# Building the flag lane masks on the Vector engine, interleaved with the sort masks, instead of on GpSimd

A Trainium2 kernel in raw Bass, reviewed for correctness before it was run.

## The reference

~~~python
import numpy as np
import jax
import jax.numpy as jnp
def _softmax(x, axis=-1):
    return jax.nn.softmax(x, axis=axis)
def _gelu(x):
    return jax.nn.gelu(x, approximate=True)
def _silu(x):
    return jax.nn.silu(x)
def _sigmoid(x):
    return jax.nn.sigmoid(x)
def _layernorm(x, axis=-1, eps=1e-05):
    m = jnp.mean(x, axis=axis, keepdims=True)
    v = jnp.var(x, axis=axis, keepdims=True)
    return (x - m) / jnp.sqrt(v + eps)
def _scatter_add(tgt, idx, src, axis=0):
    return tgt.at[idx].add(src)
def _segment_sum(src, seg, n):
    return jax.ops.segment_sum(src, seg, n)
kernel_name = 'mk_gnn_resnorm_d1_gnn_r64_507f1e'
def setup_inputs(seed: int=0):
    np.random.seed(seed)
    _w = jnp.asarray
    def _rec_inputs():
        import jax
        import jax.numpy as jnp
        _gk = jax.random.key(seed)
        x = -0.0003713 + 1 * jax.random.normal(jax.random.fold_in(_gk, 1), (50000, 256), jnp.float32)
        src = jax.random.randint(jax.random.fold_in(_gk, 2), (12500,), 0, 50000, jnp.int32)
        dst = jnp.minimum((50000 * jax.random.uniform(jax.random.fold_in(_gk, 3), (12500,)) ** 2.0).astype(jnp.int32), 49999)
        _o = jnp.argsort(dst, stable=True)
        src = src[_o]
        dst = dst[_o]
        edge_type_8 = jax.random.randint(jax.random.fold_in(_gk, 12), (12500,), 0, 8, jnp.int32)
        return (x, src, dst, edge_type_8)
    x, src, dst, edge_type_8 = _rec_inputs()
    def _L0_gnn_setup():
        import jax, jax.numpy as jnp
        import numpy as np
        N_NODES = 50000
        N_EDGES = 12500
        IN_FEAT = 256
        OUT_FEAT = 256
        NUM_RELS = 8
        ALPHA = 0.5
        key = jax.random.key(seed)
        k1, k2, k3, k4, k5, k6 = jax.random.split(key, 6)
        x = jax.random.normal(k1, (N_NODES, IN_FEAT), dtype=jnp.float32)
        edge_index = jax.random.randint(k2, (2, N_EDGES), 0, N_NODES, dtype=jnp.int64)
        edge_type = jax.random.randint(k3, (N_EDGES,), 0, NUM_RELS, dtype=jnp.int64)
        gain = float(np.sqrt(2.0))
        lim_w = gain * float(np.sqrt(6.0 / (IN_FEAT + OUT_FEAT)))
        weight = jax.random.uniform(k4, (NUM_RELS, IN_FEAT, OUT_FEAT), dtype=jnp.float32, minval=-lim_w, maxval=lim_w)
        loop_weight = jax.random.uniform(k5, (IN_FEAT, OUT_FEAT), dtype=jnp.float32, minval=-lim_w, maxval=lim_w)
        h_bias = jnp.zeros((OUT_FEAT,), dtype=jnp.float32)
        return {'edge_index': edge_index, 'x': x, 'edge_type': edge_type, 'weight': weight, 'h_bias': h_bias, 'loop_weight': loop_weight}
    _L0_gnn_all = _L0_gnn_setup()
    _L0_gnn_in = {k: v for k, v in _L0_gnn_all.items() if k in ('weight', 'h_bias', 'loop_weight')}
    del _L0_gnn_all
    return {'x': x, 'src': src, 'dst': dst, 'edge_type_8': edge_type_8, 'L0_gnn_weight': _L0_gnn_in['weight'], 'L0_gnn_h_bias': _L0_gnn_in['h_bias'], 'L0_gnn_loop_weight': _L0_gnn_in['loop_weight']}
def reference(x, src, dst, edge_type_8, L0_gnn_weight, L0_gnn_h_bias, L0_gnn_loop_weight):
    import jax
    import jax.numpy as jnp
    def _L0_gnn_ref(edge_index, x, edge_type, weight, h_bias, loop_weight):
        import jax, jax.numpy as jnp
        import numpy as np
        N_NODES = 50000
        N_EDGES = 12500
        IN_FEAT = 256
        OUT_FEAT = 256
        NUM_RELS = 8
        ALPHA = 0.5
        num_nodes = x.shape[0]
        src, dst = (edge_index[0], edge_index[1])
        hx = jnp.einsum('ni,rio->rno', x, weight)
        msg = hx[edge_type, src]
        agg = jax.ops.segment_sum(msg, dst, num_segments=num_nodes)
        node_repr = agg * jnp.asarray(ALPHA, x.dtype) ** 0.5
        node_repr = node_repr + h_bias
        loop_message = x @ loop_weight
        node_repr = node_repr + loop_message * jnp.asarray(1.0 - ALPHA, x.dtype) ** 0.5
        return node_repr
    edge_index = jnp.stack([src, dst])
    x = _layernorm(x + _L0_gnn_ref(edge_index, x, edge_type_8, L0_gnn_weight, L0_gnn_h_bias, L0_gnn_loop_weight), axis=-1)
    return x
_drawn_inputs = setup_inputs
def setup_inputs(seed=0):
    import zlib
    import numpy as np
    out = dict(_drawn_inputs(seed))
    spreads = {'L0_gnn_h_bias': (0.0, 0.1)}
    factors = {}
    for name, (base, spread) in spreads.items():
        noise = np.random.default_rng([zlib.crc32(name.encode()), seed]).standard_normal(out[name].shape)
        drawn = base * np.exp(spread * noise) if base else spread * noise
        out[name] = jnp.asarray(drawn.astype(out[name].dtype))
    for name, factor in factors.items():
        out[name] = (out[name] * factor).astype(out[name].dtype)
    return out
~~~

## The kernel before

This version passed the check below.

Parts that the change does not touch are left out, as marked.

~~~python
from contextlib import ExitStack
import numpy as np
import concourse.bass as bass
from concourse import mybir
ALU = mybir.AluOpType
ACT = mybir.ActivationFunctionType
F32 = mybir.dt.float32
F32R = mybir.dt.float32r
F16 = mybir.dt.float16
I32 = mybir.dt.int32
AX_X = mybir.AxisListType.X
P = 128
SKIP = 1 << 20
EPS = 1e-5
RUN = P - 1
XT_RING = 4
Y_RING = 6
BLOCK_RING = 4
ROWS_RING = 6
OUT_RING = 3
FIX_RING = 16
WINDOW_RING = 8
GROUP = 7
HOLD = 8
PAUSE = 8
TAIL = 8
STORE_LATE = 6
# ... lines 28 to 51 left out
def gnn_layernorm_kernel(nc, x, src, dst, rel, weight, bias, loop_weight, out):
    N, D = x.shape
    E = src.shape[0]
    R = weight.shape[0]
    KT = D // P
    C = float(np.float32(0.5) ** np.float32(0.5))
    EC = -(-E // P)
    EROWS, EREST = E // EC, E % EC
    MT = (E + R * (P - 1)) // P
    MPAIRS = -(-MT // 2)
    MTP = 2 * MPAIRS
    FT = -(-E // RUN)
    FTP = FT + FT % 2
    GROUPS = EC // GROUP
    assert GROUPS * GROUP == EC
    BROWS = 4 * P
    BLOCKS = -(-N // BROWS)
    LAST_P = (N - (BLOCKS - 1) * BROWS) // 4
    assert (BLOCKS - 1) * BROWS + 4 * LAST_P == N and KT == 2
    MAIN = 2 * BLOCKS
    COLS = 4 * BLOCKS
    slots = schedule(MAIN, MPAIRS, FT)
    PAIRS = MAIN + MPAIRS
# ... lines 75 to 79 left out
    HELD = HOLD // 2
    LISTS_AT = HOLD + 4
    LISTS_DONE = LISTS_AT + 6
    FGROUPS = -(-FT // 4)
# ... lines 84 to 95 left out
    WINDOWS = 10
    CHUNKS = FTP // WINDOWS
    assert CHUNKS * WINDOWS == FTP and CHUNKS % 2 == 0 and WINDOWS <= 4 * BLOCK_RING
    UNIT = 8
    UNITS = -(-FTP // UNIT)
    KEYS = 1 + UNITS * UNIT * RUN + 1
    MROWS = FTP * RUN + 1
    AHEAD = 12
# ... lines 104 to 106 left out
    EARLY = FT - 5
    EARLY_STEP = BROWS * (blocks_for(EARLY - 1) - blocks_for(AHEAD - 1)) // (EARLY - AHEAD)
    EARLY_ROW = min(BROWS * blocks_for(i) - EARLY_STEP * i for i in range(EARLY))
    message_rows = nc.dram_tensor("message_rows", (MROWS, D), F32).ap()
    padded_dst = nc.dram_tensor("padded_dst", (KEYS,), I32).ap()
    with ExitStack() as ctx:
        def sb(name, shape, dt):
            return ctx.enter_context(nc.sbuf_tensor(name, shape, dt))
        def sem(name):
            return ctx.enter_context(nc.semaphore(name))
# ... lines 117 to 169 left out
        FIELDS = 3
        lane_of = keys[:, :, :, :].rearrange("p a b d -> p (a b d)")[:, 0:GROUP * P].bitcast(F16).rearrange("p (c l) -> p c l", l=P)
        sort_space = gathered[:, :, :].rearrange("p a d -> p (a d)").bitcast(F16)
        tile_of = sort_space[:, 0:2 * GROUP * FIELDS * MTP].rearrange("p (c v m) -> p c v m", v=FIELDS, m=MTP)
        one_tile = sort_space[:, 2 * GROUP * FIELDS * MTP:2 * GROUP * (FIELDS + 1) * MTP].rearrange("p (c m) -> p c m", m=MTP)
        column_of = sb("column_of", [P, 2 * GROUP, COLS + 2], F16)
        xt_full = message_out[:, :, :].rearrange("p (a t) d -> p a (t d)", t=2)
        lo_of = y_fix[:, :, :].rearrange("p a d -> p (a d)")[:, 0:32 * P].bitcast(F16).rearrange("p (c l) -> p c l", l=P)
# ... lines 178 to 186 left out
        rel_i, src_i, dst_i, pos_i, hi_i, lo_i, e1_i, node_i, node_hi_i, src_high, edge_low, edge_high, src_low = (scratch(EC, I32) for _ in range(13))
        rel_f, pos_f, e1_f, dead, node_lo, node_hi = (scratch(EC) for _ in range(6))
        lane_h, tile_h = (scratch(EC // 2).bitcast(F16) for _ in range(2))
        fields = scratch(FIELDS * EC // 2).bitcast(F16).rearrange("p (c v) -> p c v", v=FIELDS)
# ... lines 191 to 195 left out
        iota_f = scratch(P)
        lane_iota = scratch(P // 2).bitcast(F16)
        column_i = scratch(COLS + 2, I32)
        column_f = scratch(COLS + 2)
# ... lines 200 to 207 left out
        xt_ps = [ctx.enter_context(nc.psum_tensor(f"xt_ps{i}", [P, 2 * D], F32)) for i in range(2)]
        y_ps = [ctx.enter_context(nc.psum_tensor(f"y_ps{i}", [P, 2 * D], F32)) for i in range(Y_RING)]
# ... lines 210 to 222 left out
        counts_summed = sem("counts_summed")
        nodes_ready = sem("nodes_ready")
        lo_built = sem("lo_built")
        columns_built = sem("columns_built")
        flag_grouped = sem("flag_grouped")
# ... lines 228 to 311 left out
        def block_rows(table, b):
            return table[b * BROWS:b * BROWS + 4 * block_parts(b), :].rearrange("(p t) d -> p t d", t=4)
        def lane_mask(c):
            if c < 64:
                return lo_of[:, c, :]
            return lo_of_more[:, c - 64, :] if c < 96 else lo_of_last[:, c - 96, :]
        def group_columns(k):
            return [(k * GROUP + i, (k % 2) * GROUP + i) for i in range(GROUP)]
        def message_tiles(j):
            return [t for t in range(2) if 2 * j + t < MT]
# ... lines 322 to 339 left out
        PART = R * KT * D // 8
        WINDOWS_AT = g_at[MPAIRS - 1] + 6
# ... lines 342 to 345 left out
        def startup(step_f, step_s, step_m, late):
            sorts = 0
            for k in range(GROUPS):
                step_f(k)
                while sorts < GROUPS and 2.5 + 4 * sorts < 4.9 * (k - 3):
                    step_s(sorts)
                    sorts += 1
                if 0 <= k - late - 2 < HOLD:
                    step_m(k - late - 2)
            for k in range(sorts, GROUPS):
                step_s(k)
        def needs_repair(eng):
# ... lines 358 to 361 left out
        def _(sp):
# ... lines 363 to 388 left out
            pads = MROWS - (E + 1)
            assert pads % 2 == 0 and pads // 2 <= P
            sp.dma_start(message_rows[E + 1:MROWS, :].rearrange("(p t) d -> p (t d)", t=2), zero[0:pads // 2, :]).then_inc(pads_out, 16)
            sp.wait_ge(pads_out, 16 * (5 + (tail > whole)))
# ... lines 393 to 398 left out
            for s in range(len(slots) + STORE_LATE):
                kind, n, f = at_slot(s)
                if kind == "m" and n % 2 and n // 2 + BLOCK_RING < BLOCKS:
                    sp.wait_ge(turned, s + 1)
                    load_block(n // 2 + BLOCK_RING)
                if 2 * HOLD - 2 <= s < 3 * HOLD - 2 and s % 2 == 0:
                    store_block((s - 2 * HOLD + 2) // 2)
                if s - STORE_LATE in block_end and s - STORE_LATE >= HOLD:
                    store_block(block_end[s - STORE_LATE])
                if s == HOLD:
                    sp.wait_ge(group_sorted, GROUPS)
                    sp.dma_start(key_i[0:FTP, :], windows).then_inc(keys_in, 16)
                    sp.dma_start(next_i[0:FTP, :], after).then_inc(keys_in, 16)
# ... lines 412 to 418 left out
                if f is not None:
                    if f + 6 < FT:
                        wait(sp, f_product, f - 1)
                        load_window(f + 6)
                    if f % UNIT == UNIT - 1 and f // UNIT + 2 < UNITS:
                        sp.wait_ge(same_built, f + 1)
                        load_keys(f // UNIT + 2)
# ... lines 426 to 428 left out
            with sp.If(needs_repair(sp)):
                sp.wait_ge(repair_open, 1)
                with sp.Fori(0, FTP) as i:
# ... lines 432 to 434 left out
                    with sp.Fori(0, CHUNKS // 2) as c:
                        for half in range(2):
                            sp.wait_ge(chunk_used, i * CHUNKS + c * 2 + half + 1)
                            past(sp, sp_past)
                            sp.dma_start(message_chunk[half][:, 0:WINDOWS, :],
                                         message_windows[bass.ds((c * 2 + half) * WINDOWS, WINDOWS), :, :].rearrange("j p d -> p j d")).then_inc(chunk_loaded[half], 16)
        @block.gpsimd
        def _(pool):
            nc.gpsimd.memset(minus[:, :], -1).then_inc(pool_consts, 1)
            nc.gpsimd.memset(zero[:, :], 0.0).then_inc(pool_consts, 1)
            nc.gpsimd.iota(riota_i[:, :], [[1, R]], base=0, channel_multiplier=0).then_inc(pool_consts, 1)
            nc.gpsimd.iota(iota_i[:, :], [[1, P]], base=0, channel_multiplier=0).then_inc(pool_consts, 1)
            nc.gpsimd.iota(e1_i[:, :], [[1, EC]], base=1, channel_multiplier=EC).then_inc(pool_consts, 1)
            nc.gpsimd.iota(column_i[:, :], [[1, COLS + 2]], base=-1, channel_multiplier=0).then_inc(pool_consts, 1)
            nc.gpsimd.memset(ones[:, :], 1.0).then_inc(pool_consts, 1)
            nc.gpsimd.memset(ident[:, :], 0.0).then_inc(pool_consts, 1)
            nc.gpsimd.memset(eps[:, :], EPS).then_inc(pool_consts, 1)
            pool.wait_ge(pool_consts, 9)
            nc.gpsimd.affine_select(out=ident[:, :], in_=ident[:, :], compare_op=ALU.not_equal, fill=1.0, base=0,
                                    pattern=[[-1, P]], channel_multiplier=1).then_inc(pool_consts, 1)
            nc.gpsimd.affine_select(out=upper[:, :], in_=ones[:, :], compare_op=ALU.is_gt, fill=0.0, base=0,
                                    pattern=[[1, P]], channel_multiplier=-1).then_inc(pool_consts, 1)
            nc.gpsimd.iota(early_bound_i[:, :], [[0, 1]], base=EARLY_ROW, channel_multiplier=EARLY_STEP).then_inc(bound_made, 1)
            pool.wait_ge(bound_made, 1)
            nc.gpsimd.tensor_copy(early_bound[:, :], early_bound_i[:, :]).then_inc(bound_made, 1)
            pool.wait_ge(bound_made, 2)
            nc.gpsimd.affine_select(out=early_bound[:, :], in_=early_bound[:, :], compare_op=ALU.is_gt, fill=float(SKIP), base=EARLY,
                                    pattern=[[0, 1]], channel_multiplier=-1).then_inc(bound_made, 1)
            def gather(j):
                for t in message_tiles(j):
                    c = 2 * j + t
                    nc.gpsimd.indirect_dma_start(gathered[:, c % (2 * ROWS_RING), :], None, x,
                                                 bass.IndirectOffsetOnAxis(ap=src_at[:, c:c + 1], axis=0),
                                                 bounds_check=N - 1, oob_is_err=False).then_inc(rows_gathered[j % ROWS_RING], 16)
            def scatter(j):
                for t in message_tiles(j):
                    c = 2 * j + t
                    nc.gpsimd.indirect_dma_start(message_rows, bass.IndirectOffsetOnAxis(ap=edge_at[:, c:c + 1], axis=0),
                                                 message_out[:, c % (2 * OUT_RING), :], None,
                                                 bounds_check=MROWS - 1, oob_is_err=False).then_inc(scattered[j % OUT_RING], 16)
            held = [0] * BLOCK_RING
            def wait_stored(blocks):
                for i in range(BLOCK_RING):
                    n = (blocks - 1 - i) // BLOCK_RING + 1
                    if n > held[i]:
                        pool.wait_ge(stored[i], 16 * n)
                        held[i] = n
            def gather_fix(i):
                blocks = blocks_for(i) if i < EARLY else BLOCKS
                rows = min(N, blocks * BROWS)
                wait_stored(blocks)
                nc.gpsimd.indirect_dma_start(y_fix[:, i % FIX_RING, :], None, out[0:rows, :],
                                             bass.IndirectOffsetOnAxis(ap=fix_at[:, i:i + 1], axis=0),
                                             bounds_check=rows - 1, oob_is_err=False).then_inc(fix_gathered[(i // 4) % 4], 16)
            def scatter_fix(i):
                nc.gpsimd.indirect_dma_start(out, bass.IndirectOffsetOnAxis(ap=fix_at[:, i:i + 1], axis=0),
                                             y_fix[:, i % FIX_RING, :], None,
                                             bounds_check=N - 1, oob_is_err=False).then_inc(fix_scattered[(i // 4) % 4], 16)
            pool.wait_ge(nodes_ready, 2)
            for k in range(GROUPS):
                for c in range(k * GROUP, (k + 1) * GROUP):
                    last = nc.gpsimd.tensor_scalar(lane_mask(c), lane_iota[:, :], node_lo[:, c:c + 1], None, ALU.is_equal)
                last.then_inc(lo_built, 1)
            pool.wait_ge(list_ready, 2)
            for j in range(ROWS_RING):
                gather(j)
            early_fix = 0
            for j in range(MPAIRS):
                if j + ROWS_RING < MPAIRS:
                    pool.wait_ge(turned, g_at[j] + 1)
                    gather(j + ROWS_RING)
                else:
                    if early_fix == 0:
                        pool.wait_ge(fix_lists_ready, 2)
                        pool.wait_ge(flags_ready, 2)
                    for i in range(early_fix, early_fix + 2):
                        gather_fix(i)
                    early_fix += 2
                pool.wait_ge(message_moved, j + 1)
                scatter(j)
            assert early_fix == AHEAD
            for n in range(FGROUPS):
                for i in group_tiles(n):
                    pool.wait_ge(f_normed, i + 1)
                    scatter_fix(i)
                for i in group_tiles(n + 3):
                    if i == 4 * (n + 3) and n >= 1:
                        pool.wait_ge(fix_scattered[(n - 1) % 4], fix_gathers(n - 1))
                    gather_fix(i)
            for n in range(FGROUPS - 4, FGROUPS):
                pool.wait_ge(fix_scattered[n % 4], fix_gathers(n))
            for j in range(MPAIRS - OUT_RING, MPAIRS):
                pool.wait_ge(scattered[j % OUT_RING], scatters_done(j))
            wait_stored(BLOCKS)
            with pool.If(needs_repair(pool)):
                pool.sem_inc(repair_open, 1)
                with pool.Fori(0, FTP) as i:
                    pool.wait_ge(rows_ready, i + 1)
                    past(pool, pool_past)
                    nc.gpsimd.indirect_dma_start(gathered[:, 0, :], None, x, bass.IndirectOffsetOnAxis(ap=rows_i[:, 0:1], axis=0),
                                                 bounds_check=N - 1, oob_is_err=False).then_inc(repair_gathered, 16)
                    pool.wait_ge(repair_result, i + 1)
                    past(pool, pool_past)
                    nc.gpsimd.indirect_dma_start(out, bass.IndirectOffsetOnAxis(ap=rows_i[:, 0:1], axis=0), repair_y, None,
                                                 bounds_check=N - 1, oob_is_err=False).then_inc(repair_written, 16)
                    pool.wait_ge(repair_written, 16 * i + 16)
                    pool.sem_inc(repair_done, 1)
        @block.vector
        def _(dve):
            steps = [0]
            def link(ins):
                steps[0] += 1
                ins.then_inc(dve_step, 1)
                dve.wait_ge(dve_step, steps[0])
            nc.vector.memset(rel_i[:, :], R).then_inc(dve_consts, 1)
            nc.vector.memset(src_i[:, :], 0).then_inc(dve_consts, 1)
            nc.vector.memset(dst_i[:, :], SKIP).then_inc(dve_consts, 1)
            nc.vector.memset(prior[:, :], 0.0).then_inc(dve_consts, 1)
            dve.wait_ge(pool_consts, 11)
            dve.wait_ge(dve_consts, 4)
            nc.vector.tensor_copy(riota[:, :], riota_i[:, :])
            nc.vector.tensor_copy(lane_iota[:, :], iota_i[:, :])
            nc.vector.tensor_copy(column_f[:, :], column_i[:, :])
            nc.vector.tensor_copy(e1_f[:, :], e1_i[:, :])
            nc.vector.tensor_scalar(edge_low[:, :], e1_i[:, :], 15, 6, ALU.bitwise_and, ALU.logical_shift_left)
            link(nc.vector.tensor_scalar(edge_high[:, :], e1_i[:, :], 4, None, ALU.logical_shift_right))
            nc.vector.tensor_copy(fields[:, :, 2], edge_high[:, :])
            nc.vector.tensor_scalar(dead[:, :], e1_f[:, :], E + 0.5, 512.0, ALU.is_gt, ALU.mult)
            dve.wait_ge(rel_in, 32)
            link(nc.vector.tensor_copy(rel_f[:, :], rel_i[:, :]))
            oh = onehot.rearrange("p (r c) -> p r c", r=R)
            rn = running.rearrange("p (r c) -> p r c", r=R)
            pl = placed.rearrange("p (r c) -> p r c", r=R)
            link(nc.vector.tensor_tensor(oh, rel_f.unsqueeze(1).broadcast_to([P, R, EC]), riota.unsqueeze(2).broadcast_to([P, R, EC]), ALU.is_equal))
            nc.vector.tensor_reduce(count[:, :], oh, AX_X, ALU.add).then_inc(counts_ready, 1)
            dve.wait_ge(dst_in, 32)
            nc.vector.tensor_scalar(lo_i[:, :], dst_i[:, :], 2, P - 1, ALU.logical_shift_right, ALU.bitwise_and)
            nc.vector.tensor_scalar(node_hi_i[:, :], dst_i[:, :], 9, 2, ALU.logical_shift_right, ALU.logical_shift_left)
            link(nc.vector.tensor_scalar(node_i[:, :], dst_i[:, :], 3, None, ALU.bitwise_and))
            link(nc.vector.tensor_tensor(node_hi[:, :], node_hi_i[:, :], node_i[:, :], ALU.add))
            nc.vector.tensor_copy(node_lo[:, :], lo_i[:, :]).then_inc(nodes_ready, 1)
            nc.vector.tensor_scalar(node_hi[:, :], node_hi[:, :], -1.0, 0.5, ALU.mult, ALU.add).then_inc(nodes_ready, 1)
            dve.wait_ge(nodes_ready, 2)
            link(nc.vector.tensor_tensor_scan(running[:, :], onehot[:, :], onehot[:, :], 0.0, ALU.add, ALU.max))
            nc.vector.tensor_copy(prior[:, 1:R], rn[:, 0:R - 1, EC - 1])
            dve.wait_ge(src_in, 32)
            nc.vector.tensor_scalar(src_low[:, :], src_i[:, :], 1023, None, ALU.bitwise_and)
            link(nc.vector.tensor_scalar(src_high[:, :], src_i[:, :], 10, None, ALU.logical_shift_right))
            nc.vector.tensor_copy(fields[:, :, 0], src_low[:, :])
            nc.vector.tensor_tensor(fields[:, :, 1], src_high[:, :], edge_low[:, :], ALU.add)
            dve.wait_ge(counts_summed, 1)
            link(nc.vector.tensor_scalar(tot_i[:, :], misc_ps[:, R:2 * R], float(P - 1), None, ALU.add))
            link(nc.vector.tensor_scalar(tiles_i[:, :], tot_i[:, :], 7, None, ALU.logical_shift_right))
            link(nc.vector.tensor_copy(tiles_f[:, :], tiles_i[:, :]))
            link(nc.vector.tensor_tensor_scan(incl[:, :], tiles_f[:, :], tiles_f[:, :], 0.0, ALU.add, ALU.max))
            link(nc.vector.tensor_tensor(start[:, :], incl[:, :], tiles_f[:, :], ALU.subtract))
            link(nc.vector.scalar_tensor_tensor(out=offset[:, :], in0=start[:, :], scalar=float(P), in1=prior[:, :], op0=ALU.mult, op1=ALU.subtract))
            link(nc.vector.scalar_tensor_tensor(out=count[:, :], in0=offset[:, :], scalar=-1.0, in1=misc_ps[:, 0:R], op0=ALU.add, op1=ALU.add))
            link(nc.vector.tensor_tensor(pl, rn, count.unsqueeze(2).broadcast_to([P, R, EC]), ALU.add))
            link(nc.vector.tensor_tensor(rn, pl, oh, ALU.mult))
            link(nc.vector.tensor_reduce(pos_f[:, :], running.rearrange("p (r c) -> p c r", r=R), AX_X, ALU.add))
            link(nc.vector.tensor_copy(pos_i[:, :], pos_f[:, :]))
            nc.vector.tensor_scalar(hi_i[:, :], pos_i[:, :], 7, None, ALU.logical_shift_right)
            link(nc.vector.tensor_scalar(lo_i[:, :], pos_i[:, :], P - 1, None, ALU.bitwise_and))
            nc.vector.tensor_copy(lane_h[:, :], lo_i[:, :])
            link(nc.vector.tensor_tensor(tile_h[:, :], hi_i[:, :], dead[:, :], ALU.add))
            def build_sort(k):
                cols = slice(k * GROUP, (k + 1) * GROUP)
                to = slice((k % 2) * GROUP, (k % 2 + 1) * GROUP)
                wait(dve, group_sorted, k - 1)
                nc.vector.tensor_tensor(one_tile[:, to, :], lane_iota[:, 0:MTP].unsqueeze(1).broadcast_to([P, GROUP, MTP]),
                                        tile_h[:, cols].unsqueeze(2).broadcast_to([P, GROUP, MTP]), ALU.is_equal).then_inc(tiles_marked, 1)
                nc.vector.tensor_tensor(lane_of[:, to, :], lane_iota[:, :].unsqueeze(1).broadcast_to([P, GROUP, P]),
                                        lane_h[:, cols].unsqueeze(2).broadcast_to([P, GROUP, P]), ALU.is_equal)
                dve.wait_ge(tiles_marked, k + 1)
                nc.vector.tensor_tensor(tile_of[:, to, :, :], one_tile[:, to, :].unsqueeze(2).broadcast_to([P, GROUP, FIELDS, MTP]),
                                        fields[:, cols, :].unsqueeze(3).broadcast_to([P, GROUP, FIELDS, MTP]), ALU.mult).then_inc(masks_sorted, 1)
            def prepare_weights():
                dve.wait_ge(loop_in, 16)
                dve.wait_ge(bias_in, 16)
                link(nc.vector.tensor_scalar(w_main[:, :], w_main[:, :], C, None, ALU.mult))
                for k in range(KT):
                    d = w_main[:, k * D + k * P:k * D + k * P + P]
                    link(nc.vector.tensor_tensor(d, d, ident[:, :], ALU.add))
                wm = w_main[:, :].rearrange("p (k n) -> p k n", k=KT)
                nc.vector.tensor_reduce(w_mean[:, 0:KT], wm, AX_X, ALU.add)
                link(nc.vector.tensor_reduce(w_mean[:, KT:KT + 1], bias_b[:, :], AX_X, ALU.add))
                link(nc.vector.tensor_scalar(w_mean[:, 0:KT + 1], w_mean[:, 0:KT + 1], 1.0 / D, None, ALU.mult))
                for k in range(KT):
                    d = w_main[:, k * D:(k + 1) * D]
                    nc.vector.tensor_scalar(d, d, w_mean[:, k:k + 1], None, ALU.subtract)
                nc.vector.tensor_copy(bias_rows[:, :], zero[:, :])
                nc.vector.tensor_copy(ones_r[:, :], ones[:, :])
                link(nc.vector.tensor_scalar(bias_b[:, :], bias_b[:, :], w_mean[:, KT:KT + 1], None, ALU.subtract))
                nc.vector.tensor_copy(bias_rows[0:1, :].rearrange("p (t d) -> p t d", t=2), bias_b[0:1, :].unsqueeze(1).broadcast_to([1, 2, D]))
                nc.vector.tensor_copy(bias_high[:, :], bias_b[:, :])
                link(nc.vector.tensor_copy(w_high[:, :], w_main[:, :]))
                nc.vector.tensor_tensor(bias_rows[32:33, :].rearrange("p (t d) -> p t d", t=2), bias_b[32:33, :].unsqueeze(1).broadcast_to([1, 2, D]),
                                        bias_high[32:33, :].bitcast(F32).unsqueeze(1).broadcast_to([1, 2, D]), ALU.subtract).then_inc(w_ready, 1)
                nc.vector.tensor_tensor(w_low[:, :], w_main[:, :], w_high[:, :].bitcast(F32), ALU.subtract).then_inc(w_ready, 1)
            for k in range(GROUPS):
                build_sort(k)
                if k == 1:
                    prepare_weights()
            nc.vector.tensor_copy(iota_f[:, :], iota_i[:, :])
            dve.wait_ge(group_sorted, GROUPS)
            link(nc.vector.tensor_copy(found[:, :], sorted_ps))
            nc.vector.tensor_scalar(found_high[:, :], found[:, MTP:2 * MTP], 63, 10, ALU.bitwise_and, ALU.logical_shift_left)
            nc.vector.tensor_scalar(found_low[:, :], found[:, MTP:2 * MTP], 6, None, ALU.logical_shift_right)
            link(nc.vector.tensor_scalar(found_edge[:, :], found[:, 2 * MTP:3 * MTP], 4, None, ALU.logical_shift_left))
            nc.vector.tensor_tensor(src_at[:, :], found_high[:, :], found[:, 0:MTP], ALU.add).then_inc(list_ready, 1)
            link(nc.vector.tensor_tensor(found_edge[:, :], found_edge[:, :], found_low[:, :], ALU.add))
            link(nc.vector.tensor_scalar(empty[:, :], found_edge[:, :], 0.0, float(SKIP), ALU.is_equal, ALU.mult))
            nc.vector.tensor_tensor(edge_at[:, :], found_edge[:, :], empty[:, :], ALU.add).then_inc(list_ready, 1)
            ge = rel_ge[0:1, :].rearrange("p (k r) -> p k r", r=R - 1)
            link(nc.vector.tensor_tensor(ge, iota_f[0:1, 0:MTP].unsqueeze(2).broadcast_to([1, MTP, R - 1]),
                                         start[0:1, 1:R].unsqueeze(1).broadcast_to([1, MTP, R - 1]), ALU.is_ge))
            link(nc.vector.tensor_reduce(rel_n[0:1, :], ge, AX_X, ALU.add))
            nc.vector.tensor_scalar(w_offset[:, :], rel_n[0:1, :], float(KT * D), None, ALU.mult).then_inc(offsets_ready, 1)
            for part in range(8):
                dve.wait_ge(rel_high, part + 1)
                at_part = slice(part * PART, (part + 1) * PART)
                nc.vector.tensor_tensor(w_rel_low[:, at_part], w_rel[:, at_part], w_rel_high[:, at_part].bitcast(F32), ALU.subtract).then_inc(rel_split, 1)
            def low(q):
                if q >= PAIRS or q < HOLD:
                    return
                dve.wait_ge(copied, q + 1)
                nc.vector.tensor_tensor(xt_low[:, q % XT_RING, :], xt_ps[q % 2][:, :], xt_high[:, q % XT_RING, :].bitcast(F32), ALU.subtract).then_inc(low_done, 1)
            def take_stats(m):
                b = m // 2
                wait(dve, moments, b - 3 - HELD)
                dve.wait_ge(product, m_at[m] + 1)
                for t in range(2):
                    last = nc.vector.bn_stats(stats[:, ln_slot(b), 2 * (m % 2) + t, :], product_tile(m_at[m], t))
                last.then_inc(stats_done, 1)
            def take_held_stats(m):
                dve.wait_ge(raw_moved, m + 1)
                for t in range(2):
                    last = nc.vector.bn_stats(stats[:, ln_slot(m // 2), 2 * (m % 2) + t, :], y_tile(m, t))
                last.then_inc(held_stats, 1)
            def aggregate(b):
                slot = ln_slot(b)
                dve.wait_ge(stats_done, 2 * (b - HELD) + 2)
                for i in range(4):
                    last = nc.vector.bn_aggr(mean_var[:, slot, i, :], stats[:, slot, i, :])
                last.then_inc(moments, 1)
                dve.wait_ge(moments, b - HELD + 1)
                nc.vector.tensor_tensor(masked[:, slot, :], mean_var[:, slot, :, 1], no_edge[:, 4 * b:4 * b + 4], ALU.mult).then_inc(masked_ready, 1)
            def aggregate_held(b):
                slot = ln_slot(b)
                dve.wait_ge(held_stats, 2 * b + 2)
# ... lines 686 to 697 left out
            def same_keys(i):
                if i == 0 or i % UNIT == 0:
                    dve.wait_ge(keys_filled, i // UNIT + 1)
                wait(dve, f_product, i - WINDOW_RING + 1)
                nc.vector.tensor_scalar(same[:, i % WINDOW_RING, :], keys[:, (i // UNIT) % 2, i % UNIT, :], row_key[:, i:i + 1], None, ALU.is_equal).then_inc(same_built, 1)
            def add_rows(i):
                dve.wait_ge(fix_gathered[(i // 4) % 4], fix_gathers(i // 4))
# ... lines 705 to 727 left out
            def prepare_lists(k):
                if k == 0:
                    dve.wait_ge(keys_in, 32)
                    nc.vector.tensor_copy(key_f[0:FTP, :], key_i[0:FTP, :])
                    link(nc.vector.tensor_copy(next_f[0:FTP, :], next_i[0:FTP, :]))
                    link(nc.vector.tensor_tensor(key_eq[0:FTP, :], key_f[0:FTP, :], next_f[0:FTP, :], ALU.is_equal))
                    link(nc.vector.scalar_tensor_tensor(out=key_at[0:FTP, :], in0=key_eq[0:FTP, :], scalar=float(SKIP), in1=key_f[0:FTP, :], op0=ALU.mult, op1=ALU.add))
                    nc.vector.memset(key_at[0:FTP, 0:1], float(SKIP)).then_inc(keys_ready, 1)
# ... lines 736 to 753 left out
            low(HOLD + 1)
            dve.wait_ge(flag_grouped, GROUPS)
            nc.vector.tensor_copy(column_f[:, :], flag_ps).then_inc(flags_ready, 1)
            dve.wait_ge(flags_ready, 1)
# ... lines 758 to 763 left out
            for s in range(HOLD, len(slots) + 6):
                kind, n, f = at_slot(s)
                kind_before, before, f_before = at_slot(s - 1)
                if s < 2 * HOLD and s % 2 == 0:
                    aggregate_held((s - HOLD) // 2)
                if s < 2 * HOLD and s % 2 == 1:
                    reciprocals_held((s - HOLD) // 2)
                if s - 2 in block_end and s - 2 >= HOLD:
                    reciprocals(block_end[s - 2])
                if s - 3 in group_end:
                    fix_reciprocals(group_end[s - 3])
                low(s + 2)
                if s < 2 * HOLD - 2:
                    take_held_stats(s - HOLD + 2)
                if kind_before == "m" and s > HOLD:
                    take_stats(before)
                if s - 3 in group_end:
                    fix_shifts(group_end[s - 3])
                if s - 1 in block_end and s > HOLD:
                    aggregate(block_end[s - 1])
                if f_before is not None:
# ... lines 785 to 789 left out
                if s == f_at[0] - 3:
                    for i in range(3):
                        same_keys(i)
                if f is not None and f + 3 < FT:
                    same_keys(f + 3)
                prepare_lists(s - LISTS_AT)
            with dve.If(needs_repair(dve)):
# ... lines 797 to 803 left out
                with dve.Fori(0, FTP) as i:
# ... lines 805 to 811 left out
                    past(dve, dve_past)
                    then(nc.vector.tensor_scalar(later, own_keys, key, None, ALU.is_equal), 1)
                    then(nc.vector.tensor_tensor(later, later, upper[:, :], ALU.mult), 2)
                    then(nc.vector.tensor_reduce(later_n[:, :], later, AX_X, ALU.add), 3)
# ... lines 816 to 820 left out
                    with dve.Fori(0, CHUNKS // 2) as c:
                        for half in range(2):
                            dve.wait_ge(chunk_used, i * CHUNKS + c * 2 + half + 1)
                            past(dve, dve_past)
                            for k in range(WINDOWS):
                                last = nc.vector.tensor_scalar(masks[half][:, k, :], own_keys, edge_key[:, bass.ds((c * 2 + half) * WINDOWS + k, 1)], None, ALU.is_equal)
                            last.then_inc(masks_built, 1)
                    dve.wait_ge(masks_built, i * CHUNKS + CHUNKS)
# ... lines 829 to 842 left out
        def _(act):
# ... lines 844 to 919 left out
            copy_xt(1)
            act.wait_ge(nodes_ready, 2)
            startup(flag_group, lambda k: None, raw_move, 1)
            for k in range(8):
                split_high(k)
            for s in range(HOLD, len(slots) + 8):
                kind, n, f = at_slot(s)
                if s < 2 * HOLD and s % 2 == 1:
                    deviation_held((s - HOLD) // 2)
                if s - 2 in block_end and s - 2 >= HOLD:
                    deviation(block_end[s - 2])
                if s - 2 in group_end:
# ... lines 932 to 935 left out
                if HOLD + 2 <= s < 2 * HOLD + 2:
                    norm_held(s - HOLD - 2)
                if s - 2 in block_end and s - 2 >= HOLD:
                    norm(2 * block_end[s - 2])
                if s - 3 in block_end and s - 3 >= HOLD:
                    norm(2 * block_end[s - 3] + 1)
                if at_slot(s - 1)[0] == "g":
# ... lines 943 to 947 left out
                if s == f_at[0] - 5:
                    fill_keys(0)
                if f is not None and f % UNIT == 2 and f // UNIT + 1 < UNITS and (f // UNIT + 1) * UNIT < FT:
                    fill_keys(f // UNIT + 1)
            with act.If(needs_repair(act)):
# ... lines 953 to 964 left out
        def _(pe):
# ... lines 966 to 993 left out
            def multiply(q, offsets):
# ... lines 995 to 1008 left out
                for t in range(2):
# ... lines 1010 to 1013 left out
                    for k in range(KT):
                        first, end = kind == "g" and k == 0, k == KT - 1 and (kind == "g" or t == 1)
                        high, low = xt_high[:, q % XT_RING, :], xt_low[:, q % XT_RING, :]
                        ws = slice(k * D, (k + 1) * D)
# ... lines 1018 to 1036 left out
            def flag_group(k):
                pe.wait_ge(columns_built, k + 1)
                pe.wait_ge(lo_built, k + 1)
                for c, slot in group_columns(k):
                    last = nc.tensor.matmul(flag_ps, lane_mask(c), column_of[:, slot, :], start=c == 0, stop=c == EC - 1)
                last.then_inc(flag_grouped, 1)
            def sort_group(k):
# ... lines 1044 to 1101 left out
_INS = ["x", "src", "dst", "edge_type_8", "L0_gnn_weight", "L0_gnn_h_bias", "L0_gnn_loop_weight"]
def kernel(**inputs):
# ... lines 1104 to 1107 left out
    for name in _INS:
        a = np.ascontiguousarray(inputs[name])
        arrays[f"in_{name}"] = a
        args.append(nc.dram_tensor(f"in_{name}", a.shape, mybir.dt.from_np(a.dtype), kind="ExternalInput").ap())
    args.append(nc.dram_tensor("out_rows", inputs["x"].shape, F32, kind="ExternalOutput").ap())
# ... lines 1113 to 1116 left out
~~~

## The change

The 98 one-hot lane masks that feed the flag matmuls move from the Pool queue to the Vector engine, which handles elementwise compares faster. Groups 0 and 1 are built as soon as `node_lo` exists, while the counts are still being summed. The other twelve groups follow their matching `build_sort(k)`, so the PE receives both kinds of mask at a steady pace. Pool is then free to start its gathers as soon as `list_ready` allows.

~~~diff
--- before.py
+++ after.py
@@ -489,13 +489,8 @@
             def scatter_fix(i):
                 nc.gpsimd.indirect_dma_start(out, bass.IndirectOffsetOnAxis(ap=fix_at[:, i:i + 1], axis=0),
                                              y_fix[:, i % FIX_RING, :], None,
                                              bounds_check=N - 1, oob_is_err=False).then_inc(fix_scattered[(i // 4) % 4], 16)
-            pool.wait_ge(nodes_ready, 2)
-            for k in range(GROUPS):
-                for c in range(k * GROUP, (k + 1) * GROUP):
-                    last = nc.gpsimd.tensor_scalar(lane_mask(c), lane_iota[:, :], node_lo[:, c:c + 1], None, ALU.is_equal)
-                last.then_inc(lo_built, 1)
             pool.wait_ge(list_ready, 2)
             for j in range(ROWS_RING):
                 gather(j)
             early_fix = 0
@@ -581,8 +576,14 @@
             nc.vector.tensor_scalar(src_low[:, :], src_i[:, :], 1023, None, ALU.bitwise_and)
             link(nc.vector.tensor_scalar(src_high[:, :], src_i[:, :], 10, None, ALU.logical_shift_right))
             nc.vector.tensor_copy(fields[:, :, 0], src_low[:, :])
             nc.vector.tensor_tensor(fields[:, :, 1], src_high[:, :], edge_low[:, :], ALU.add)
+            def build_lanes(k):
+                for c in range(k * GROUP, (k + 1) * GROUP):
+                    last = nc.vector.tensor_scalar(lane_mask(c), lane_iota[:, :], node_lo[:, c:c + 1], None, ALU.is_equal)
+                last.then_inc(lo_built, 1)
+            build_lanes(0)
+            build_lanes(1)
             dve.wait_ge(counts_summed, 1)
             link(nc.vector.tensor_scalar(tot_i[:, :], misc_ps[:, R:2 * R], float(P - 1), None, ALU.add))
             link(nc.vector.tensor_scalar(tiles_i[:, :], tot_i[:, :], 7, None, ALU.logical_shift_right))
             link(nc.vector.tensor_copy(tiles_f[:, :], tiles_i[:, :]))
@@ -633,8 +634,10 @@
                                         bias_high[32:33, :].bitcast(F32).unsqueeze(1).broadcast_to([1, 2, D]), ALU.subtract).then_inc(w_ready, 1)
                 nc.vector.tensor_tensor(w_low[:, :], w_main[:, :], w_high[:, :].bitcast(F32), ALU.subtract).then_inc(w_ready, 1)
             for k in range(GROUPS):
                 build_sort(k)
+                if k >= 2 and k < GROUPS:
+                    build_lanes(k)
                 if k == 1:
                     prepare_weights()
             nc.vector.tensor_copy(iota_f[:, :], iota_i[:, :])
             dve.wait_ge(group_sorted, GROUPS)
~~~

## The check

The check is the build for the chip, then a run in the instruction-level simulator with its race detector on. The run must end, and the outputs must be finite and agree with the reference within bounds. The ways it can end:

A. it passes
B. a data race: two accesses to the same memory (SBUF, PSUM or DRAM) that nothing orders, a PSUM bank conflict among them
C. a semaphore race: a wait that different increments can meet, or an increment or clear that is not ordered with a wait and can change what the wait sees
D. deadlock or hang: instructions wait on each other for ever, whether the build finds the cycle, the simulator stops, or the run times out
E. NaN or inf turns up in an output or on the way
F. wrong values: finite, but they differ from the reference by more than the check allows
G. a read of memory that was never written or still holds another tile's data, or an access out of bounds
H. the build refuses the kernel: no space, an operand or instruction that the hardware rules do not allow, or a check of the builder such as low-precision accumulation
I. the chip stops the program with an error

## The review, before the run

**Sizes.** E = 12500 gives EC = 98, so with GROUP = 7 there are GROUPS = 14.

**Counts.** `build_lanes` runs for k = 0 and 1 up front and for k = 2..13 in the loop. That is 14 increments of `lo_built`, in order and from one engine. The last wait in `flag_group` asks for 14. Totals match, with no second incrementer.

**Operands.** `lane_iota` is written early on the same queue, and linked steps stand between. `node_lo` is closed by `dve.wait_ge(nodes_ready, 2)`. The Trainium skill's VectorE page warns that same-engine read-after-write needs a semaphore; here there is one. The instruction form is the old one on another engine: f16 data and an fp32 pointer scalar. No build refusal is visible.

**Reuse of the masks' memory.** `lo_of` lies over `y_fix`, whose next writer is `gather_fix` on Pool. Pool waits for `flags_ready` 2. DVE raises `flags_ready` only after `dve.wait_ge(flag_grouped, GROUPS)`, so all mask writes and PE reads come first. The homes of `lo_of_more` and `lo_of_last` are not shown. Their new writes still follow `nodes_ready`, and PE consumption still follows `lo_built`.

**Pool.** Dropping its `nodes_ready` wait is harmless, because `list_ready` comes later from DVE.

**Progress: the place that deserves least trust.** The masks used to come from a queue that did not depend on the sort. They now sit behind `build_sort(k)`, which begins with `wait(dve, group_sorted, k - 1)` because `tile_of`, `one_tile` and `lane_of` have two halves.

- k = 0 and k = 1 ask for -1 and 0, so they do not block. `prepare_weights` then needs only loaded data and constants.
- k = 2 asks for `group_sorted >= 1`, meaning the PE has completed `sort_group(0)`.
- At that moment DVE has issued only `build_lanes(0)` and `build_lanes(1)`, so `lo_built` is 2.

PE order is fixed by `startup`, which calls `step_f(k)` first and admits a sort only when `2.5 + 4 * sorts < 4.9 * (k - 3)`. For sort 0:

- k = 0..3: the right side is at most 0, so no sort is admitted.
- k = 4: 2.5 < 4.9, so sort 0 is admitted.

The PE stream is therefore flag 0, flag 1, flag 2, flag 3, flag 4, sort 0, with held-block work between. `flag_group(2)` begins with `pe.wait_ge(columns_built, k + 1)` and `pe.wait_ge(lo_built, k + 1)`, the latter needing `lo_built >= 3`.

The cycle closes. PE at `flag_group(2)` waits for `lo_built` 3. That comes from `build_lanes(2)`, queued on DVE after `build_sort(2)`. DVE stands there waiting for `group_sorted` 1, which comes from `sort_group(0)`, behind flags 2, 3 and 4 on the PE. Both queues run in order, and no other engine raises either semaphore in the code shown. ACT, SP and Pool then stall too: Pool on `list_ready`, and SP on `group_sorted` at s = HOLD at the latest.

Timing does not enter into it. Two pre-built groups match the two-slot sort ring, but the PE runs flags five ahead of the first sort. `build_sort(k)` would need lanes 0..k+2 already built at k = 2 and 3. Each mask has its own storage, so building further ahead would cost no space.

The PE's own `startup` call is left out. ACT's call passes `flag_group` as `step_f`, and PE defines the matching `flag_group` and `sort_group`, so the same order is nearly certain. Only a different PE order would rescue this version.

**Numerics.** The same compare produces the same 0/1 masks, so values would not change if it ran.

Chances: A 4%, B 2%, C 1%, D 90%, E 0.5%, F 0.5%, G 1%, H 1%, I 0%.

Forecast: D

## The result

The version deadlocked.

~~~text
DeadlockException: Deadlock detected!
simulate(): machine quiescent with 40 timeline(s) still parked — deadlock:
  core 0 I-2439: parked on SemWait { wait: SyncWait { sync_type: semaphore, id: 120, ant_name: Some("group_sorted"), wait_mode: sem_ge_imm, wait_value: Some(1), wait_reg: None }, receive_overhead_ns: 7 }
  core 0 I-2440: parked on DeviceAcquire { device: Engine { engine: DVE, component: WAIT_STAGE }, role: OTHER, parts: DeviceParts { mask: 65535, mode: 0 } }
  core 0 I-2442: parked on DeviceAcquire { device: Engine { engine: DVE, component: WAIT_STAGE }, role: OTHER, parts: DeviceParts { mask: 65535, mode: 0 } }
  core 0 I-2443: parked on DeviceAcquire { device: Engine { engine: DVE, component: WAIT_STAGE }, role: OTHER, parts: DeviceParts { mask: 65535, mode: 0 } }
  core 0 I-2444: parked on DeviceAcquire { device: Engine { engine: DVE, component: WAIT_STAGE }, role: OTHER, parts: DeviceParts { mask: 65535, mode: 0 } }
  core 0 I-2445: parked on DeviceAcquire { device: Engine { engine: DVE, component: WAIT_STAGE }, role: OTHER, parts: DeviceParts { mask: 65535, mode: 0 } }
  core 0 I-2446: parked on DeviceAcquire { device: Engine { engine: DVE, component: WAIT_STAGE }, role: OTHER, parts: DeviceParts { mask: 65535, mode: 0 } }
  core 0 I-2447: parked on DeviceAcquire { device: Engine { engine: DVE, component: WAIT_STAGE }, role: OTHER, parts: DeviceParts { mask: 65535, mode: 0 } }
  core 0 I-2448: parked on DeviceAcquire { device: Engine { engine: DVE, component: WAIT_STAGE }, role: OTHER, parts: DeviceParts { mask: 65535, mode: 0 } }
  core 0 I-2454: parked on DeviceAcquire { device: Engine { engine: DVE, component: ISSUE_QUEUE }, role: OTHER, parts: DeviceParts { mask: 65535, mode: 0 } }
  core 0 I-6229: parked on SemWait { wait: SyncWait { sync_type: semaphore, id: 143, ant_name: Some("turned"), wait_mode: sem_ge_imm, wait_value: Some(3), wait_reg: None }, receive_overhead_ns: 8 }
  core 0 I-6231: parked on DeviceAcquire { device: Engine { engine: Activation, component: WAIT_STAGE }, role: OTHER, parts: DeviceParts { mask: 65535, mode: 0 } }
  core 0 I-6233: parked on DeviceAcquire { device: Engine { engine: Activation, component: WAIT_STAGE }, role: OTHER, parts: DeviceParts { mask: 65535, mode: 0 } }
  core 0 I-6234: parked on DeviceAcquire { device: Engine { engine: Activation, component: WAIT_STAGE }, role: OTHER, parts: DeviceParts { mask: 65535, mode: 0 } }
  core 0 I-6235: parked on DeviceAcquire { device: Engine { engine: Activation, component: WAIT_STAGE }, rol
~~~

## The repair

A later version passed the same check. Against the failing version:

~~~diff
--- before.py
+++ after.py
@@ -575,20 +575,20 @@
             dve.wait_ge(src_in, 32)
             nc.vector.tensor_scalar(src_low[:, :], src_i[:, :], 1023, None, ALU.bitwise_and)
             link(nc.vector.tensor_scalar(src_high[:, :], src_i[:, :], 10, None, ALU.logical_shift_right))
             nc.vector.tensor_copy(fields[:, :, 0], src_low[:, :])
             nc.vector.tensor_tensor(fields[:, :, 1], src_high[:, :], edge_low[:, :], ALU.add)
             def build_lanes(k):
                 for c in range(k * GROUP, (k + 1) * GROUP):
                     last = nc.vector.tensor_scalar(lane_mask(c), lane_iota[:, :], node_lo[:, c:c + 1], None, ALU.is_equal)
                 last.then_inc(lo_built, 1)
-            build_lanes(0)
-            build_lanes(1)
+            for k in range(5):
+                build_lanes(k)
             dve.wait_ge(counts_summed, 1)
             link(nc.vector.tensor_scalar(tot_i[:, :], misc_ps[:, R:2 * R], float(P - 1), None, ALU.add))
             link(nc.vector.tensor_scalar(tiles_i[:, :], tot_i[:, :], 7, None, ALU.logical_shift_right))
             link(nc.vector.tensor_copy(tiles_f[:, :], tiles_i[:, :]))
             link(nc.vector.tensor_tensor_scan(incl[:, :], tiles_f[:, :], tiles_f[:, :], 0.0, ALU.add, ALU.max))
             link(nc.vector.tensor_tensor(start[:, :], incl[:, :], tiles_f[:, :], ALU.subtract))
             link(nc.vector.scalar_tensor_tensor(out=offset[:, :], in0=start[:, :], scalar=float(P), in1=prior[:, :], op0=ALU.mult, op1=ALU.subtract))
             link(nc.vector.scalar_tensor_tensor(out=count[:, :], in0=offset[:, :], scalar=-1.0, in1=misc_ps[:, 0:R], op0=ALU.add, op1=ALU.add))
             link(nc.vector.tensor_tensor(pl, rn, count.unsqueeze(2).broadcast_to([P, R, EC]), ALU.add))
@@ -629,20 +629,20 @@
                 link(nc.vector.tensor_scalar(bias_b[:, :], bias_b[:, :], w_mean[:, KT:KT + 1], None, ALU.subtract))
                 nc.vector.tensor_copy(bias_rows[0:1, :].rearrange("p (t d) -> p t d", t=2), bias_b[0:1, :].unsqueeze(1).broadcast_to([1, 2, D]))
                 nc.vector.tensor_copy(bias_high[:, :], bias_b[:, :])
                 link(nc.vector.tensor_copy(w_high[:, :], w_main[:, :]))
                 nc.vector.tensor_tensor(bias_rows[32:33, :].rearrange("p (t d) -> p t d", t=2), bias_b[32:33, :].unsqueeze(1).broadcast_to([1, 2, D]),
                                         bias_high[32:33, :].bitcast(F32).unsqueeze(1).broadcast_to([1, 2, D]), ALU.subtract).then_inc(w_ready, 1)
                 nc.vector.tensor_tensor(w_low[:, :], w_main[:, :], w_high[:, :].bitcast(F32), ALU.subtract).then_inc(w_ready, 1)
             for k in range(GROUPS):
                 build_sort(k)
-                if k >= 2 and k < GROUPS:
-                    build_lanes(k)
+                if k + 5 < GROUPS:
+                    build_lanes(k + 5)
                 if k == 1:
                     prepare_weights()
             nc.vector.tensor_copy(iota_f[:, :], iota_i[:, :])
             dve.wait_ge(group_sorted, GROUPS)
             link(nc.vector.tensor_copy(found[:, :], sorted_ps))
             nc.vector.tensor_scalar(found_high[:, :], found[:, MTP:2 * MTP], 63, 10, ALU.bitwise_and, ALU.logical_shift_left)
             nc.vector.tensor_scalar(found_low[:, :], found[:, MTP:2 * MTP], 6, None, ALU.logical_shift_right)
             link(nc.vector.tensor_scalar(found_edge[:, :], found[:, 2 * MTP:3 * MTP], 4, None, ALU.logical_shift_left))
             nc.vector.tensor_tensor(src_at[:, :], found_high[:, :], found[:, 0:MTP], ALU.add).then_inc(list_ready, 1)
~~~

## Which parts matter

Each of these was run through the same check:

- only the part of the repair at lines 584 to 585 (from `build_lanes(0)`) of the failing version: read memory that it had not written, or went out of bounds ("RuntimeError: Attempt to read data for sbuf tensor y_fix (id: 18) accessed memory that's uninitialized")
- only the part of the repair at lines 638 to 639 (from `if k >= 2 and k < GROUPS:`) of the failing version: read memory that it had not written, or went out of bounds ("RuntimeError: Attempt to read data for sbuf tensor y_fix (id: 18) accessed memory that's uninitialized")

## Why

**Places in code order.** On the PE, `startup` calls `step_f(k)` and then admits sorts under `2.5 + 4 * sorts < 4.9 * (k - 3)`. For the first sort the right side must exceed 2.5. It is at most 0 for k = 0..3 and 4.9 at k = 4. The queue is therefore flag groups 0 to 4, then `sort_group(0)`.

On DVE, the failing version issues `build_lanes(0)` and `build_lanes(1)`, then `build_sort(0)`, `build_sort(1)`, `prepare_weights()`, `build_sort(2)`, and only then `build_lanes(2)`.

**Who waits for whom.** `flag_group(2)` waits with `pe.wait_ge(lo_built, k + 1)`, which is 3, while `lo_built` stands at 2. The third increment belongs to `build_lanes(2)`, which is queued behind `build_sort(2)`. That call begins with `wait(dve, group_sorted, k - 1)`, which is 1. The increment it needs comes from `sort_group(0)`, which on the PE lies behind `flag_group(2)`, `flag_group(3)` and `flag_group(4)`. Each queue holds what the other needs.

The message fits. One instruction is parked on `group_sorted` with `wait_value: Some(1)`, and the next ones are parked on the DVE `WAIT_STAGE`. Among the waits on `group_sorted` in the printed code, only k = 2 of `build_sort` asks for 1: its other calls ask for other values of k - 1, and the waits outside it ask for GROUPS, which is 14. ACT is parked on `turned` at 3. Nothing printed shows which engine raises `turned`; a stalled PE would explain it.

Before the change the masks came from Pool, whose mask loop waited only for `nodes_ready`. The move put them behind a wait on the sort.

**The repair.** It builds groups 0 to 4 up front, so `lo_built` reaches 5 before any wait on the sort, and the PE can pass flag 4 and reach `sort_group(0)`. The loop then issues `build_lanes(k + 5)` for k = 0..8, giving 5 + 9 = 14 increments in group order.

From there flag group k needs `build_sort(k - 5)`, which needs `sort_group(k - 7)`. By the `startup` formula that sort always stands ahead of flag group k, so no cycle remains. This is a cure: the queue order changes and no wait is weakened.

**The parts.** Neither half works alone; both runs ended in an uninitialised read of `y_fix`, under which `lo_of` lies. The counts explain it:

- First half only: five groups up front, then the old loop builds group 2 again after `build_sort(2)`. `lo_built` becomes 6, and `flag_group(5)` passes with columns 35 to 41 unwritten.
- Second half only: after groups 0 and 1, the loop at k = 0 builds group 5. `lo_built` becomes 3, and `flag_group(2)` passes with columns 14 to 20 unwritten. Groups 2 to 4 are never built, and the total would be 11 instead of 14.

In both, the count stops meaning "groups 0 to n - 1 are built". The error names the tensor, not the group, so the groups are inferred. The repair has no unrelated lines.

**Not settled.** The PE's own `startup` call and the definition of `wait` are left out, and the printed report ends before any PE entry. That the PE stood at `flag_group(2)` is therefore deduced. A lead shorter than five up front might also do, for example three with `build_lanes(k + 3)` in the loop, which still puts five groups ahead of `build_sort(2)` (not run).

## On a chip

It would hang on a chip too, since the cycle lies in the program order of two engines and in semaphore counts, not in the simulator's timing. The Trainium skill's page on debugging hangs lists an unsatisfiable set of semaphore waits as a cause, and its TensorE page says that matmuls stay in program order and only weight loads are pulled ahead, so `sort_group(0)` could not overtake the flags. No chip run is shown.

## The review in hindsight

The review named the cycle and chose the right letter. The deciding step was evaluating the `startup` condition with numbers: "k = 4: 2.5 < 4.9, so sort 0 is admitted." That put flag groups 2 to 4 ahead of the first sort, against only two pre-built lane groups.

It also placed DVE's stop at `group_sorted` 1, the value the tool later printed. Its remark that lanes "0..k+2" must be built before `build_sort(k)` at k = 2 and 3 is met by the repair, which has issued groups 0 to 6 before `build_sort(2)` and 0 to 7 before `build_sort(3)`.

It marked the PE's `startup` call as left out and took the order from ACT's call and the matching helper names, which the outcome supports. It noted that the increments of `lo_built` come in order from one engine, but did not say that `lo_built` is a bare count whose meaning depends on building groups in order and once each. The failing version kept that rule, so this was no flaw in the forecast, but it is what breaks when only half of the repair is applied.

## What to carry to other kernels

When a producer moves from one engine's queue to another, list every wait that now stands ahead of it in the new queue. Then expand the consumer's schedule with real numbers to see whether those waits depend on the consumer getting past the moved data. The lead to build ahead depends on how far the consumer runs before each release, the first and the later ones, and not on the depth of the ring that is being throttled alone. If a semaphore counts groups, change the prologue and the loop together, so that every group is built once and in order; otherwise the count can pass over data that was never written, as the counts of both half-repairs do.
